# A change to a kernel

A Trainium2 kernel in raw Bass for eight cores. Each change is traced through the code before it is run; then its result is given, and at the end why.

## The inputs

The reference program's inputs, by name, type and shape, before any split over the cores:

~~~text
L0_attn_hidden_states: float32 [8, 256, 128]
L0_attn_W_qkv: float32 [2048, 128]
L0_attn_conv_w: float32 [2048, 1, 4]
L0_attn_W_z: float32 [1024, 128]
L0_attn_W_b: float32 [16, 128]
L0_attn_W_a: float32 [16, 128]
L0_attn_dt_bias: float32 [16]
L0_attn_A_log: float32 [16]
L0_attn_norm_weight: float32 [64]
L0_attn_W_out: float32 [128, 1024]
L0_ffn_Win: float32 [128, 64]
L0_ffn_bin_: float32 [64]
L0_ffn_W1: float32 [64, 16]
L0_ffn_b1: float32 [64, 16]
L0_ffn_W2: float32 [64, 16]
L0_ffn_b2: float32 [64]
L0_ffn_Wout: float32 [64, 128]
L0_ffn_bout: float32 [128]
L1_attn_Wq: float32 [16, 128, 64]
L1_attn_Wk: float32 [16, 128, 64]
L1_attn_Wv: float32 [16, 128, 64]
L1_attn_Wp: float32 [1024, 128]
L1_attn_bp: float32 [128]
L1_attn_rel_table: float32 [33, 16]
L1_ffn_Wg: float32 [128, 8]
L1_ffn_We: float32 [8, 128, 128]
L1_ffn_be: float32 [8, 128]
~~~

## The kernel

This version passes the check below. Parts that the changes do not touch are left out, as marked.

~~~python
from contextlib import ExitStack
import concourse.bass as bass
from concourse import mybir
ALU = mybir.AluOpType
ACT = mybir.ActivationFunctionType
F32 = mybir.dt.float32
AX_X = mybir.AxisListType.X
PART = 128
BANK = 512
TOKENS = 2 * PART
WIDTH = 128
LN_EPS = 1e-5
RMS_EPS = 1e-6
MASKED = -1e30
HEADS, KH, REP, DK, TAPS = 16, 8, 2, 64, 4
KEYS, VALS = KH * DK, HEADS * DK
QT, VT = KEYS // PART, VALS // PART
BLK = 3 * PART
CH = 32
# ... lines 20 to 32 stand in the diff
        self.tiles = [ctx.enter_context(nc.psum_tensor(f"bank{s}", [PART, BANK], F32)) for s in range(8)]
        self.filled_sem = [ctx.enter_context(nc.semaphore(f"bank{s}_filled")) for s in range(8)]
        self.used_sem = [ctx.enter_context(nc.semaphore(f"bank{s}_used")) for s in range(8)]
        self.products, self.finishes, self.place, self.turn = [0] * 8, [0] * 8, {}, 0
    def take(self, name, finishes=1):
        s, self.turn = self.turn, (self.turn + 1) % 8
        assert name not in self.place, name
        before = self.finishes[s]
        self.products[s] += 1
        self.finishes[s] += finishes
        self.place[name] = (s, self.products[s], before, self.finishes[s])
        return self.tiles[s]
    def tile(self, name):
        return self.tiles[self.place[name][0]]
    def filled(self, name):
        return self.filled_sem[self.place[name][0]]
    def used(self, name):
        return self.used_sem[self.place[name][0]]
    def free_at(self, name):
        s, _, before, _ = self.place[name]
        return self.used_sem[s], before
# ... lines 54 to 59 left out
class LayerNorm:
# ... lines 61 to 76 left out
    def run_output(self, dve, g, dst, src):
        dve.wait_ge(self.moments, 2 * g + 2)
        dve.wait_ge(self.roots, 2 * g + 2)
        return self.nc.vector.tensor_scalar(dst, src, self.mv[g][:, 0:1], self.rstd[g][:], ALU.subtract, ALU.mult)
def heads_of(ap, d=DK):
    return ap.rearrange("p (n d) -> p n d", d=d)
def sandwich(nc, ins, out):
    with ExitStack() as ctx:
        def sb(name, shape):
            return ctx.enter_context(nc.sbuf_tensor(name, shape, F32))
        def sem(name):
            return ctx.enter_context(nc.semaphore(name))
        def part_of(whole, at, *shape):
            size = 1
            for n in shape:
                size *= n
            flat_part = whole[:, at:at + size]
            if len(shape) == 1:
                return flat_part
            if len(shape) == 2:
                return flat_part.rearrange("p (a b) -> p a b", b=shape[1])
            return flat_part.rearrange("p (a b c) -> p a b c", b=shape[1], c=shape[2])
        banks = Banks(nc, ctx)
        starts, ones, eps = sb("starts", [PART, BLK]), sb("ones", [1, PART]), sb("eps", [PART, 2])
        ident = starts[:, 0:PART]
        before = sb("before", [PART, EXPERTS, EXPERTS])
        x_res = sb("x_res", [PART, 2, WIDTH])
        small, dt_A = sb("small", [PART, 8 * TAPS + 1]), sb("dt_A", [HEADS, 2])
        wqkv, wz, wba = sb("wqkv", [PART, 2 * KEYS + VALS]), sb("wz", [PART, VALS]), sb("wba", [PART, 2 * HEADS])
# ... lines 106 to 110 left out
        wq, wk, wv = part_of(wqkv, 0, AHEADS * AD), part_of(wqkv, AHEADS * AD, AHEADS * AD), wz
# ... lines 112 to 114 left out
        minus_A = sb("minus_A", [HEADS, 2])
        xn = sb("xn", [PART, 2, WIDTH])
        xnT_pad = sb("xnT_pad", [PART, TAPS - 1 + TOKENS])
        xnT = xnT_pad[:, TAPS - 1:]
        yk_yq = sb("yk_yq", [PART, 8 * TOKENS])
        yk, yq = part_of(yk_yq, 0, 4, TOKENS), part_of(yk_yq, 4 * TOKENS, 4, TOKENS)
        Y_tile = sb("Y_tile", [PART, 2, VALS])
        beta_exp, beta = sb("beta_exp", [PART, 2 * HEADS]), sb("beta", [PART, 2 * HEADS])
        a_row, gate = sb("a_row", [HEADS, TOKENS]), sb("gate", [HEADS, TOKENS])
        rows = sb("rows", [HEADS, BLK + TOKENS])
        chunk_rows, beta_ch = sb("chunk_rows", [PART, 2, CH]), sb("beta_ch", [PART, CH])
# ... lines 126 to 132 stand in the diff
        D, BK = part_of(D_tile, 0, HEADS, BLK), part_of(BK_tile, 0, HEADS, BLK)
        T_tiles, M_tiles = sb("T_tiles", [PART, 4 * HEADS * PART]), sb("M_tiles", [PART, 2 * HEADS * PART])
        TT, TB = ([part_of(T_tiles, (2 * n + g) * HEADS * PART, HEADS, PART) for g in range(2)] for n in range(2))
        wv_taps = part_of(M_tiles, 0, TAPS, VALS)
        MT = [part_of(M_tiles, g * HEADS * PART, HEADS, PART) for g in range(2)]
        V, Z = ([sb(f"{n}{g}", [PART, VALS]) for g in range(2)] for n in ("V", "Z"))
        U = V
        ssq, rms = ([sb(f"{n}{g}", [PART, HEADS]) for g in range(2)] for n in ("ssq", "rms"))
# ... lines 141 to 143 left out
        decay_dram = nc.dram_tensor("decay_dram", [HEADS, BLK], F32)
        chunk_dram = nc.dram_tensor("chunk_dram", [2, 2, HEADS, PART], F32)
        kk_dram = nc.dram_tensor("kk_dram", [2, KH, PART, CH], F32)
        T_dram, TB_dram = (nc.dram_tensor(n, [2, HEADS, NCH, CH, CH], F32) for n in ("T_dram", "TB_dram"))
# ... lines 148 to 150 left out
        hidden = [part_of(T_tiles, (2 + g) * HEADS * PART, TILES, PART) for g in range(2)]
        qT, kT, AV = ([part_of(D_tile, (2 * n + g) * 8 * PART, 8, PART) for g in range(2)] for n in range(3))
        probs = [part_of(yk_yq, i * 2 * TOKENS, 2, TOKENS) for i in range(AHEAD)]
        bias = part_of(BK_tile, 0, AHEADS, TOKENS)
        wp = part_of(BK_tile, AHEADS * TOKENS, AHEADS * AD)
        we = part_of(BK_tile, AHEADS * TOKENS + AHEADS * AD, EXPERTS * WIDTH)
        least = [sb(f"least{i}", [PART, 2]) for i in range(AHEAD)]
        sums, recip = ([sb(f"{n}{g}", [PART, AHEADS]) for g in range(2)] for n in ("sums", "recip"))
        PT = part_of(T_tiles, 0, AHEADS, TOKENS)
        AO, AOT = ([part_of(M_tiles, (2 * n + g) * AHEADS * AD, AHEADS * AD) for g in range(2)] for n in range(2))
# ... lines 161 to 169 left out
        made, zeroed = sem("constants_made"), sem("tiles_zeroed")
        in_x, in_small, in_k, in_q, in_v, in_z, in_out, in_ffn, in_table, in_attn, in_moe, in_bias, in_wp, in_we, in_taps = (
            sem(f"in_{n}") for n in ("x", "small", "k", "q", "v", "z", "out", "ffn", "table", "attn", "moe", "bias", "wp", "we", "taps"))
        normed = sem("normed")
        A_done, gate_steps, softplus, decays = sem("A_done"), sem("gate_steps"), sem("softplus"), sem("decays")
        beta_in, beta_steps = sem("beta_in"), sem("beta_steps")
        tapped, conv, silu = sem("tapped"), sem("conv"), sem("silu")
        v_scaled = sem("v_scaled")
        decay_out, decay_in, scanned = sem("decay_out"), [sem(f"decay_in{i}") for i in range(4)], sem("scanned")
# ... lines 179 to 185 stand in the diff
        gated, squared, summed, rooted, h_ready = (sem(n) for n in ("gated", "squared", "summed", "rooted", "h_ready"))
        res_delta, res_ffn, res_attn, res_moe = (sem(n) for n in ("res_delta", "res_ffn", "res_attn", "res_moe"))
        delta_out = sem("delta_out")
        ffn_prep, w2_scaled, bias_row, f_normed = sem("ffn_prep"), sem("w2_scaled"), sem("bias_row"), sem("f_normed")
        spread, bias_out = sem("table_spread"), sem("bias_out")
        a_normed, scored, exped, recips = sem("a_normed"), sem("scored"), sem("exped"), sem("recips")
        m_normed, gating, m_exped, mixing = sem("m_normed"), sem("gating"), sem("m_exped"), sem("mixing")
        stored = sem("stored")
        def half(h):
            return slice(h * BANK, (h + 1) * BANK)
        def head(n):
            return slice(n * DK, (n + 1) * DK)
        def near_cols(g, c):
            at = 2 * g * PART + c * CH
            return slice(at, at + CH)
        def pair(j):
            first = 4 * (j // 2) + j % 2
            return slice(first, first + 3, 2)
        DIAG = [slice(0, PART), slice(2 * PART, BLK)]
# ... lines 205 to 209 left out
        with nc.Block() as block:
            @block.tensor
            def _(pe):
                pe.wait_ge(made, 3)
                def transposed(name, src, n=1):
                    ps = banks.take(name)
                    pe.wait_ge(*banks.free_at(name))
                    for i in range(n):
                        last = nc.tensor.transpose(ps[:, i * PART:(i + 1) * PART], src[:, i * PART:(i + 1) * PART], ident)
                    last.then_inc(banks.filled(name), 1)
                def project(name, col):
                    ps = banks.take(name)
                    pe.wait_ge(*banks.free_at(name))
# ... lines 223 to 226 left out
                    last.then_inc(banks.filled(name), 1)
                ps = banks.take("xT")
                pe.wait_ge(*banks.free_at("xT"))
# ... lines 230 to 232 left out
                last.then_inc(banks.filled("xT"), 1)
# ... lines 234 to 238 left out
                ps = banks.take("beta")
                pe.wait_ge(*banks.free_at("beta"))
                for g in range(2):
                    last = nc.tensor.matmul(ps[:, g * HEADS:(g + 1) * HEADS], xnT[:, g * PART:(g + 1) * PART],
                                            wba[:, 0:HEADS], start=True, stop=True)
                last.then_inc(banks.filled("beta"), 1)
                ps = banks.take("rows")
                pe.wait_ge(*banks.free_at("rows"))
                nc.tensor.matmul(ps[0:HEADS, 0:TOKENS], wba[:, HEADS:2 * HEADS], xnT[:], start=True, stop=True)
                nc.tensor.matmul(ps[0:HEADS, TOKENS:2 * TOKENS], wba[:, 0:HEADS], xnT[:], start=True, stop=True
                                 ).then_inc(banks.filled("rows"), 1)
# ... lines 250 to 255 left out
                for i in range(4):
                    ps = banks.take(f"near{i}", finishes=4)
                    pe.wait_ge(*banks.free_at(f"near{i}"))
                    if i % 2 == 0:
                        pe.wait_ge(silu, i // 2 + 1)
                    for n in range(2):
                        k = keys(yk, pair(i).start + 2 * n)
                        for g in range(2):
                            at = (2 * n + g) * PART
                            cols = slice(g * PART, (g + 1) * PART)
                            last = nc.tensor.matmul(ps[:, at:at + PART], k[:, cols], k[:, cols], start=True, stop=True)
                    last.then_inc(banks.filled(f"near{i}"), 1)
                def values_in(g, h):
                    ps = banks.take(f"v{g}{h}")
                    pe.wait_ge(*banks.free_at(f"v{g}{h}"))
                    for tap in range(TAPS):
                        if g == 0 and h == 0:
                            pe.wait_ge(v_scaled, tap + 1)
                        at = g * PART + tap
                        last = nc.tensor.matmul(ps[:], xnT_pad[:, at:at + PART], wv_taps[:, tap, half(h)],
                                                start=(tap == 0), stop=(tap == TAPS - 1))
                    last.then_inc(banks.filled(f"v{g}{h}"), 1)
                def gate_z(g, h):
                    ps = banks.take(f"z{g}{h}")
                    pe.wait_ge(*banks.free_at(f"z{g}{h}"))
                    nc.tensor.matmul(ps[:], xnT[:, g * PART:(g + 1) * PART], wz[:, half(h)], start=True, stop=True
                                     ).then_inc(banks.filled(f"z{g}{h}"), 1)
# ... lines 283 to 285 left out
                pe.wait_ge(made, 8)
# ... lines 287 to 290 left out
                pe.wait_ge(*banks.free_at("ffn_bias"))
                nc.tensor.matmul(ps[0:1, 0:WIDTH], b2_col[:], wout_raw[:], start=True, stop=True
                                 ).then_inc(banks.filled("ffn_bias"), 1)
                def products(name, y, kh, parts):
                    ps = banks.take(f"{name}{kh}")
                    pe.wait_ge(*banks.free_at(f"{name}{kh}"))
# ... lines 297 to 301 left out
                    last.then_inc(banks.filled(f"{name}{kh}"), 1)
                for kh in range(KH):
                    products("kk", yk, kh, (0, 1))
                def each_head(name, h, left, right):
                    ps = banks.take(name)
                    pe.wait_ge(*banks.free_at(name))
# ... lines 308 to 310 left out
                    last.then_inc(banks.filled(name), 1)
                def far(g, i):
                    ps = banks.take(f"m{g}{i}")
                    pe.wait_ge(*banks.free_at(f"m{g}{i}"))
# ... lines 315 to 321 left out
                    last.then_inc(banks.filled(f"m{g}{i}"), 1)
# ... lines 323 to 339 left out
                def outputs(g, h):
                    ps = banks.take(f"o{g}{h}")
                    pe.wait_ge(*banks.free_at(f"o{g}{h}"))
# ... lines 343 to 345 left out
                    for n in range(HALF):
                        m = h * HALF + n
                        for j in range(g + 1):
                            at = (g + j) * PART
                            last = nc.tensor.matmul(ps[:, head(n)], BQ[:, m, at:at + PART], U[j][:, head(m)],
                                                    start=(j == 0), stop=(j == g))
                    last.then_inc(banks.filled(f"o{g}{h}"), 1)
# ... lines 353 to 356 left out
                def tail_out(g):
                    ps = banks.take(f"delta{g}")
                    pe.wait_ge(*banks.free_at(f"delta{g}"))
# ... lines 360 to 365 left out
                    last.then_inc(banks.filled(f"delta{g}"), 1)
# ... lines 367 to 400 left out
                def ffn(g):
                    pe.wait_ge(*banks.used_at(f"fT{g}"))
                    for i in range(2):
                        ps = banks.take(f"hid{g}{i}")
                        pe.wait_ge(*banks.free_at(f"hid{g}{i}"))
# ... lines 406 to 409 left out
                        last.then_inc(banks.filled(f"hid{g}{i}"), 1)
                    ps = banks.take(f"ffn{g}")
                    pe.wait_ge(*banks.free_at(f"ffn{g}"))
# ... lines 413 to 420 left out
                    last.then_inc(banks.filled(f"ffn{g}"), 1)
# ... lines 422 to 424 left out
                def attn_in(g):
                    pe.wait_ge(*banks.used_at(f"aT{g}"))
                    pe.wait_ge(in_attn, 16 * 4)
                    for i in range(2):
                        for name, w in (("aq", wq), ("ak", wk)):
                            ps = banks.take(f"{name}{g}{i}")
                            pe.wait_ge(*banks.free_at(f"{name}{g}{i}"))
                            for j in range(4):
                                c = (4 * i + j) * PART
                                last = nc.tensor.matmul(ps[:, j * PART:(j + 1) * PART], w[:, c:c + PART], axT[g][:],
                                                        start=True, stop=True)
                            last.then_inc(banks.filled(f"{name}{g}{i}"), 1)
                    for i in range(2):
                        ps = banks.take(f"av{g}{i}")
                        pe.wait_ge(*banks.free_at(f"av{g}{i}"))
# ... lines 440 to 460 stand in the diff
                        pe.wait_ge(exped, PAIRS * g + j + 1)
                        for e in range(2):
                            for b in range(g + 1):
                                c = slice(b * PART, (b + 1) * PART)
                                last = nc.tensor.transpose(ps[:, e * TOKENS + b * PART:e * TOKENS + (b + 1) * PART],
                                                           probs[j % AHEAD][:, e, c], ident)
                        last.then_inc(banks.filled(f"P{g}{j}"), 1)
                    def values(h):
                        ps = banks.take(f"pv{g}{h}")
                        pe.wait_ge(*banks.free_at(f"pv{g}{h}"))
                        for b in range(g + 1):
                            pe.wait_ge(*banks.used_at(f"av{b}{h}"))
                        for n in range(8):
                            m = 8 * h + n
                            if n % 4 < 2:
                                pe.wait_ge(*banks.used_at(f"P{g}{2 * (m // 4) + m % 2}"))
                            for b in range(g + 1):
                                last = nc.tensor.matmul(ps[:, head(n)], PT[:, m, b * PART:(b + 1) * PART],
# ... lines 479 to 491 stand in the diff
                        if j == 4:
                            if g == 1:
                                moe_experts(0)
                            values(0)
                    if g == 1:
                        moe_gates(0)
                    values(1)
                    if g == 1:
                        moe_shift(0)
                def attn_out(g):
# ... lines 502 to 505 left out
                    ps = banks.take(f"attn{g}")
                    pe.wait_ge(*banks.free_at(f"attn{g}"))
                    nc.tensor.matmul(ps[:, 0:WIDTH], ones[:], bp_row[:], start=True, stop=False)
                    for c in range(8):
                        if c % 4 == 0:
                            pe.wait_ge(*banks.used_at(f"oT{g}{c // 4}"))
                        at = slice(c * PART, (c + 1) * PART)
                        last = nc.tensor.matmul(ps[:, 0:WIDTH], AOT[g][:, at], wp[:, at], start=False, stop=(c == 7))
                    last.then_inc(banks.filled(f"attn{g}"), 1)
# ... lines 515 to 517 left out
                def moe_logits(g):
                    pe.wait_ge(in_moe, 32)
                    pe.wait_ge(*banks.used_at(f"mT{g}"))
                    ps = banks.take(f"logits{g}")
                    pe.wait_ge(*banks.free_at(f"logits{g}"))
                    nc.tensor.matmul(ps[:, 0:EXPERTS], mxT[g][:], wg[:], start=True, stop=True
                                     ).then_inc(banks.filled(f"logits{g}"), 1)
                def moe_experts(g):
                    pe.wait_ge(in_we, 16)
                    for i in range(2):
                        ps = banks.take(f"e{g}{i}")
                        pe.wait_ge(*banks.free_at(f"e{g}{i}"))
                        nc.tensor.matmul(ps[:], mxT[g][:], we[:, half(i)], start=True, stop=True
                                         ).then_inc(banks.filled(f"e{g}{i}"), 1)
# ... lines 532 to 534 left out
                def moe_gates(g):
                    ps = banks.take(f"gT{g}")
                    pe.wait_ge(*banks.free_at(f"gT{g}"))
                    pe.wait_ge(gating, GATING * (g + 1))
                    nc.tensor.matmul(ps[0:EXPERTS, 0:PART], gates[g][:], ident, start=True, stop=True
                                     ).then_inc(banks.filled(f"gT{g}"), 1)
                def moe_shift(g):
                    ps = banks.take(f"be{g}")
                    pe.wait_ge(*banks.free_at(f"be{g}"))
                    pe.wait_ge(*banks.used_at(f"gT{g}"))
                    nc.tensor.matmul(ps[:, 0:WIDTH], gatesT[g][:], be_rows[:], start=True, stop=True
                                     ).then_inc(banks.filled(f"be{g}"), 1)
# ... lines 547 to 557 left out
            def _(sp):
# ... lines 559 to 565 left out
                sp.dma_start(wv_taps.rearrange("p t c -> p (t c)"), ins["v_taps"].rearrange("t c -> (t c)").unsqueeze(0)
                             .to_broadcast([PART, TAPS * VALS])).then_inc(in_taps, 16)
# ... lines 568 to 573 left out
                for i, at in enumerate((0, BLK)):
                    sp.dma_start(chunk_dram[i].rearrange("g h n -> h g n"),
                                 rows[:, at:at + TOKENS].rearrange("h (g n) -> h g n", g=2)).then_inc(chunk_out, 16)
                sp.dma_start(decay_dram[:], rows[:, 0:BLK]).then_inc(decay_out, 16)
                sp.wait_ge(chunk_out, 32)
                for i in range(2):
                    sp.dma_start(chunk_rows[:, i, :], chunk_dram[i].rearrange("g h (c n) -> (g h c) n", n=CH)
                                 ).then_inc(chunk_in[i], 16)
                def spread_decays(i):
                    at = slice(4 * i, 4 * i + 4)
                    sp.dma_start(D[:, at, :], decay_dram[at, :].unsqueeze(0).to_broadcast([PART, 4, BLK])
                                 ).then_inc(decay_in[i], 16)
# ... lines 586 to 591 left out
                for g in range(2):
                    for r in range(REP):
                        at = (g * REP + r) * CH
                        sp.dma_start(B_ch[at:at + CH, :, :], kk_dram[g].rearrange("k (c j) i -> (k c) j i", j=CH)
# ... lines 596 to 607 left out
                sp.wait_ge(TB_made, 1)
                sp.dma_start(TB_dram[:].rearrange("g h c j i -> (g h c) j i"), TB_ch[:]).then_inc(TB_out, 16)
                sp.dma_start(T_dram[:].rearrange("g h c j i -> (g h c) j i"), T_ch[:]).then_inc(T_out, 16)
                sp.wait_ge(TB_out, 16)
                def spread_chunks(dst, src, g, arrived):
                    for c in range(NCH):
                        at = slice(c * CH, (c + 1) * CH)
                        sp.dma_start(dst[g][at, :, at], src[g, :, c].rearrange("h j i -> j h i")).then_inc(arrived[g], 16)
# ... lines 616 to 621 left out
                sp.dma_start(by_distance_dram[:], by_distance[:].unsqueeze(1).to_broadcast([AHEADS, PART, SPAN])
# ... lines 623 to 637 left out
            def _(pool):
# ... lines 639 to 641 left out
                nc.gpsimd.memset(starts[:], 0.0).then_inc(made, 1)
                pool.wait_ge(made, 1)
                for at in (0, 2 * PART):
                    nc.gpsimd.affine_select(starts[:, at:at + PART], starts[:, at:at + PART], pattern=[[-1, PART]],
                                            compare_op=ALU.not_equal, fill=1.0, base=0, channel_multiplier=1
                                            ).then_inc(made, 1)
                nc.gpsimd.memset(rows[:, PART * 2:PART * 2 + 1], 0.0).then_inc(made, 1)
                nc.gpsimd.memset(eye_chunk[:], 0.0).then_inc(made, 1)
                nc.gpsimd.memset(decay_ch[:], 0.0).then_inc(made, 1)
                pool.wait_ge(made, 6)
                nc.gpsimd.affine_select(eye_chunk[:], eye_chunk[:], pattern=[[1, CH], [-1, CH]],
                                        compare_op=ALU.not_equal, fill=1.0, base=0, channel_multiplier=0).then_inc(made, 1)
                pool.wait_ge(made, 7)
                nc.gpsimd.memset(xnT_pad[:, 0:TAPS - 1], 0.0).then_inc(made, 1)
                nc.gpsimd.tensor_copy(T_ch[:], eye_chunk[:]).then_inc(made, 1)
                pool.wait_ge(in_v, 16)
                pool.wait_ge(in_taps, 16)
                for tap in range(TAPS):
                    if tap == 1:
                        pool.wait_ge(gate_steps, 5)
# ... lines 662 to 683 stand in the diff
                    for c in range(NCH):
                        nc.gpsimd.memset(BK[c * CH:(c + 1) * CH, :, near_cols(g, c)], 0.0).then_inc(near_zeroed, 1)
                unscale, first = float(AD) ** 0.5, TOKENS - 1 - MAX_REL
                nc.gpsimd.memset(by_distance[:, TOKENS:SPAN], MASKED * unscale).then_inc(spread, 1)
                pool.wait_ge(in_table, 16)
                nc.gpsimd.tensor_scalar(by_distance[:, first:TOKENS], table[:], unscale, None, ALU.mult).then_inc(spread, 1)
                nc.gpsimd.tensor_scalar(by_distance[:, 0:first], table[:, 0:1].to_broadcast([AHEADS, first]), unscale,
                                        None, ALU.mult).then_inc(spread, 1)
                pool.wait_ge(near_zeroed, 2 * NCH)
                pool.wait_ge(in_ffn, 16 * 6)
                nc.gpsimd.tensor_tensor(w2_out[:], w2_out[:], ffn_cols[:, 2, :].unsqueeze(2)
                                        .to_broadcast([PART, TILES, WIDTH]), ALU.mult).then_inc(w2_scaled, 1)
                pool.wait_ge(w2_scaled, 1)
                nc.gpsimd.memset(before[:], 1.0).then_inc(made, 1)
                pool.wait_ge(made, 10)
                nc.gpsimd.affine_select(before[:], before[:], pattern=[[1, EXPERTS], [-1, EXPERTS]],
                                        compare_op=ALU.is_gt, fill=0.0, base=0, channel_multiplier=0).then_inc(made, 1)
            @block.scalar
            def _(act):
                act.preload_act_table_set("natural_log_exp_and_others")
                act.wait_ge(made, 1)
# ... lines 705 to 728 left out
                nc.scalar.activation(beta_exp[:], banks.tile("beta")[:, 0:2 * HEADS], ACT.Exp, scale=-1.0
# ... lines 730 to 733 left out
                nc.scalar.activation(a_row[:], ps[0:HEADS, 0:TOKENS], ACT.Identity, bias=dt_A[:, 0:1]).then_inc(gate_steps, 1)
# ... lines 735 to 746 left out
                nc.scalar.activation(rows[:, BLK:], ps[0:HEADS, TOKENS:2 * TOKENS], ACT.Exp, scale=-1.0
# ... lines 748 to 752 left out
                act.wait_ge(made, 4)
# ... lines 754 to 756 left out
                def keep_near(i, c):
                    act.wait_ge(*banks.filled_at(f"near{i}"))
                    at = slice(c * CH, (c + 1) * CH)
                    src = banks.tile(f"near{i}")[at, :].rearrange("p (n g i) -> p g n i", n=2, g=2)[:, :, :, at]
                    nc.scalar.activation(kk_near[at, :, pair(i), :], src, ACT.Copy).then_inc(banks.used(f"near{i}"), 1)
# ... lines 762 to 769 left out
                act.wait_ge(made, 6)
                nc.scalar.activation(decay_ch[:, :, 1:CH], chunk_rows[:, 0, 1:CH].unsqueeze(1)
                                     .to_broadcast([PART, CH, CH - 1]), ACT.Copy).then_inc(decay_spread, 1)
# ... lines 773 to 790 left out
                act.wait_ge(made, 3)
                for t in TB + TT:
                    nc.scalar.activation(t[:], ident.unsqueeze(1).to_broadcast([PART, HEADS, PART]), ACT.Copy, scale=0.0
# ... lines 794 to 805 left out
                def roots(g):
                    for h in range(2):
                        act.wait_ge(summed, 2 * g + h + 1)
                        at = slice(h * HALF, (h + 1) * HALF)
                        nc.scalar.activation(rms[g][:, at], ssq[g][:, at], ACT.Ln, bias=eps[:, 1:2]).then_inc(rooted, 1)
                        act.wait_ge(rooted, 4 * g + 2 * h + 1)
                        nc.scalar.activation(rms[g][:, at], rms[g][:, at], ACT.Exp, scale=-0.5).then_inc(rooted, 1)
# ... lines 813 to 838 left out
                def attn_in(g):
                    for i in range(2):
                        evacuate(f"aq{g}{i}", four(qT[g][:, 4 * i:4 * i + 4, :]))
                    evacuate(f"av{g}1", four(AV[g][:, 4:8, :]))
                def scores(g):
                    def exps(j):
                        act.wait_ge(scored, PAIRS * g + j + 1)
                        for e in range(2):
                            piece = probs[j % AHEAD][:, e, 0:(g + 1) * PART]
                            last = nc.scalar.activation(piece, piece, ACT.Exp, scale=-1.0, bias=least[j % AHEAD][:, e:e + 1],
                                                        accum_out=sums[g][:, pair(j).start + 2 * e:pair(j).start + 2 * e + 1])
                        last.then_inc(exped, 1)
                    def keep(j):
                        act.wait_ge(*banks.filled_at(f"P{g}{j}"))
                        cols = slice(0, (g + 1) * PART)
                        nc.scalar.activation(PT[:, pair(j), cols], banks.tile(f"P{g}{j}")[:]
                                             .rearrange("p (e n) -> p e n", e=2)[:, :, cols], ACT.Copy
                                             ).then_inc(banks.used(f"P{g}{j}"), 1)
                    if g == 1:
                        act.wait_ge(*banks.filled_at("pv01"))
                    for j in range(AHEAD - 1):
                        exps(j)
                    for j in range(PAIRS):
                        if j + AHEAD - 1 < PAIRS:
                            exps(j + AHEAD - 1)
                        if g == 1 and j == 0:
                            moe_pre(0)
                        keep(j)
                        if g == 1 and j == 1:
                            moe_norm(0)
                        if g == 1 and j == 3:
                            moe_exp(0)
                    if g == 1:
                        moe_gates(0)
                def attn_out(g):
                    evacuate(f"oT{g}0", AOT[g][:, half(0)])
                    if g == 1:
                        moe_out(0)
                    evacuate(f"oT{g}1", AOT[g][:, half(1)])
                def attn_add(g):
                    norm_ao.run_root(act, g)
                def moe_pre(g):
                    norm_m.run_root(act, g)
# ... lines 882 to 906 left out
            def _(dve):
# ... lines 908 to 913 left out
                def convolve(name, n, y, j0, tile):
                    dve.wait_ge(tapped, n)
                    ps = banks.tile(name)
                    for back_by in range(1, TAPS):
                        for j in range(2):
# ... lines 919 to 922 left out
                            last = nc.vector.scalar_tensor_tensor(
                                dst, ps[:, j * TOKENS:(j + 1) * TOKENS - back_by], small[:, tap:tap + 1], dst, ALU.mult, ALU.add)
# ... lines 925 to 931 left out
                nc.vector.tensor_scalar(beta_exp[:], beta_exp[:], 1.0, None, ALU.add).then_inc(beta_steps, 1)
                dve.wait_ge(beta_steps, 1)
                nc.vector.reciprocal(beta[:], beta_exp[:]).then_inc(beta_steps, 1)
                def keep_near(i):
                    dve.wait_ge(*banks.filled_at(f"near{i}"))
                    for c in (0, 2):
                        at = slice(c * CH, (c + 1) * CH)
                        src = banks.tile(f"near{i}")[at, :].rearrange("p (n g i) -> p g n i", n=2, g=2)[:, :, :, at]
                        nc.vector.tensor_copy(kk_near[at, :, pair(i), :], src).then_inc(banks.used(f"near{i}"), 1)
# ... lines 941 to 945 left out
                nc.vector.tensor_scalar(beta_ch[:], chunk_rows[:, 1, :], 1.0, None, ALU.add).then_inc(beta_steps, 1)
                dve.wait_ge(beta_steps, 3)
                nc.vector.reciprocal(beta_ch[:], beta_ch[:]).then_inc(beta_steps, 1)
                dve.wait_ge(made, 7)
                def flat(t):
                    return t[:].rearrange("p j i -> p (j i)")
                over_i = beta_ch[:].unsqueeze(2).to_broadcast([PART, CH, CH])
                dve.wait_ge(decay_spread, 1)
                nc.vector.tensor_tensor_scan(flat(D_ch), flat(decay_ch), flat(eye_chunk), 0.0, ALU.mult, ALU.add
                                             ).then_inc(chunk_steps, 1)
                dve.wait_ge(beta_steps, 4)
                dve.wait_ge(chunk_steps, 1)
                nc.vector.tensor_tensor(D_ch[:], D_ch[:], over_i, ALU.mult).then_inc(chunk_steps, 1)
# ... lines 959 to 973 stand in the diff
                        dve.wait_ge(dve_solve, n)
                    nc.vector.tensor_tensor(part, B_ch[:, r, r + 1:CH].unsqueeze(1).to_broadcast(size),
                                            T_ch[:, 0:size[1], r].unsqueeze(2).to_broadcast(size), ALU.mult
                                            ).then_inc(dve_solve, 1)
                    n += 1
                    dve.wait_ge(dve_solve, n)
# ... lines 980 to 987 stand in the diff
                dve.wait_ge(*banks.used_at("ffn_bias"))
                dve.sem_inc(bias_row)
                def decayed(dst, name, kh, cols):
                    dve.wait_ge(scanned, KH + kh + 1)
                    dve.wait_ge(*banks.filled_at(f"{name}{kh}"))
                    size = [PART, REP, cols.stop - cols.start]
                    both = slice(kh, kh + KH + 1, KH)
                    return nc.vector.tensor_tensor(dst[:, both, cols], banks.tile(f"{name}{kh}")[:, cols].unsqueeze(1)
                                                   .to_broadcast(size), D[:, both, cols], ALU.mult)
                for kh in range(KH):
                    decayed(BK, "kk", kh, DIAG[0]).then_inc(beta_steps, 1)
                for kh in range(KH):
                    decayed(BK, "kk", kh, slice(PART, BLK)).then_inc(beta_steps, 1)
                    dve.wait_ge(beta_steps, 4 + KH + kh + 1)
                    dve.sem_inc(banks.used(f"kk{kh}"))
                def subtract(dst, src, name, h):
                    dve.wait_ge(*banks.filled_at(name))
                    nc.vector.tensor_tensor(dst[:, half(h)], src[:, half(h)], banks.tile(name)[:], ALU.subtract
                                            ).then_inc(banks.used(name), 1)
                def round_of(g, r, h):
                    dve.wait_ge(*banks.used_at(f"v{g}{h}"))
                    subtract(Y[g], V[g], f"y{g}{r}{h}", h)
                def solved(g, h):
                    name = f"u{g}{h}"
                    dve.wait_ge(*banks.filled_at(name))
                    at = g * HEADS + h * HALF
                    nc.vector.tensor_tensor(heads_of(U[g][:, half(h)]), heads_of(banks.tile(name)[:]),
                                            beta[:, at:at + HALF].unsqueeze(2).to_broadcast([PART, HALF, DK]), ALU.mult
                                            ).then_inc(banks.used(name), 1)
                def queries(kh):
                    decayed(BQ, "kq", kh, slice(0, BLK)).then_inc(banks.used(f"kq{kh}"), 1)
                def outputs(g):
                    for h in range(2):
# ... lines 1021 to 1023 left out
                        nc.vector.scalar_tensor_tensor(Z[g][:, half(h)], banks.tile(name)[:], float(DK) ** -0.5,
                                                       Z[g][:, half(h)], ALU.mult, ALU.mult).then_inc(banks.used(name), 1)
                        dve.wait_ge(*banks.used_at(name))
                        dve.sem_inc(gated)
                def sum_squares(g):
                    for h in range(2):
                        dve.wait_ge(squared, 2 * g + h + 1)
                        nc.vector.tensor_reduce(ssq[g][:, h * HALF:(h + 1) * HALF], heads_of(SQ[g][:, half(h)]), AX_X,
                                                ALU.add).then_inc(summed, 1)
                def scale_heads(g):
                    for h in range(2):
                        dve.wait_ge(rooted, 4 * g + 2 * h + 2)
                        at = slice(h * HALF, (h + 1) * HALF)
                        nc.vector.tensor_tensor(heads_of(Z[g][:, half(h)]), heads_of(Z[g][:, half(h)]),
                                                rms[g][:, at].unsqueeze(2).to_broadcast([PART, HALF, DK]), ALU.mult
                                                ).then_inc(h_ready, 1)
                def add_norm(norm, g, name, res):
# ... lines 1041 to 1045 left out
                    nc.vector.tensor_tensor(x_res[:, g, :], x_res[:, g, :], delta[g][:], ALU.add).then_inc(res, 1)
# ... lines 1047 to 1057 left out
                for h in range(2):
                    dve.wait_ge(*banks.used_at(f"v1{h}"))
                    subtract(V[1], V[1], f"b{h}", h)
# ... lines 1061 to 1081 left out
                nc.vector.tensor_tensor(ffn_shift[:], ffn_cols[:, 3, :], ffn_cols[:, 0, :], ALU.mult).then_inc(ffn_prep, 1)
                dve.wait_ge(ffn_prep, 1)
                nc.vector.tensor_tensor(ffn_shift[:], ffn_shift[:], ffn_cols[:, 1, :], ALU.add).then_inc(ffn_prep, 1)
# ... lines 1085 to 1098 left out
                def attn_in(g):
                    for i in range(2):
                        keep(f"ak{g}{i}", kT[g][:, 4 * i:4 * i + 4, :])
                    keep(f"av{g}0", AV[g][:, 0:4, :])
                def scores(g):
                    dve.wait_ge(in_bias, 16)
                    cols = (g + 1) * PART
                    def finish(j):
                        name = f"s{g}{j}"
                        dve.wait_ge(*banks.filled_at(name))
                        if j >= AHEAD:
                            dve.wait_ge(*banks.filled_at(f"P{g}{j - AHEAD}"))
                        elif g == 1:
                            dve.wait_ge(*banks.filled_at(f"P0{PAIRS - 1}"))
                        for e in range(2):
                            last = nc.vector.tensor_tensor_reduce(
                                probs[j % AHEAD][:, e, 0:cols], banks.tile(name)[:, e * TOKENS:e * TOKENS + cols],
                                bias[:, pair(j).start + 2 * e, TOKENS - cols:TOKENS], -float(AD) ** -0.5, -MASKED, ALU.add, ALU.min,
                                least[j % AHEAD][:, e:e + 1])
# ... lines 1118 to 1120 left out
                    def normalise(h):
                        dve.wait_ge(exped, PAIRS * g + 4 * h + 4)
                        heads = slice(8 * h, 8 * h + 8)
                        nc.vector.reciprocal(recip[g][:, heads], sums[g][:, heads]).then_inc(recips, 1)
                        name = f"pv{g}{h}"
                        dve.wait_ge(recips, 2 * g + h + 1)
                        dve.wait_ge(*banks.filled_at(name))
                        nc.vector.tensor_tensor(heads_of(AO[g][:, half(h)]), heads_of(banks.tile(name)[:]),
                                                recip[g][:, heads].unsqueeze(2).to_broadcast([PART, 8, AD]), ALU.mult
                                                ).then_inc(banks.used(name), 1)
                    for j in range(PAIRS):
                        finish(j)
                        if g == 1 and j == 2:
                            moe_pre(0)
                        if g == 1 and j == 4:
                            moe_top(0)
                        if g == 1 and j == 5:
                            moe_probs(0)
                        if g == 1 and j == 6:
                            moe_ranks(0)
                    if g == 1:
                        moe_mix(0, 0)
                    normalise(0)
                    if g == 1:
                        moe_mix(0, 1)
# ... lines 1146 to 1159 left out
                def moe_top(g):
# ... lines 1161 to 1163 left out
                    nc.vector.tensor_scalar(prob[g][:], logits, row_max[g][:], None, ALU.subtract
                                            ).then_inc(banks.used(f"logits{g}"), 1)
                def moe_probs(g):
                    dve.wait_ge(m_exped, g + 1)
                    step(nc.vector.tensor_reduce(row_sum[g][:], prob[g][:], AX_X, ALU.add))
                    step(nc.vector.reciprocal(row_sum[g][:], row_sum[g][:]))
                    step(nc.vector.tensor_scalar(prob[g][:], prob[g][:], row_sum[g][:], None, ALU.mult))
                def moe_ranks(g):
                    square = [PART, EXPERTS, EXPERTS]
                    mine, other = prob[g][:].unsqueeze(2).to_broadcast(square), prob[g][:].unsqueeze(1).to_broadcast(square)
                    step(nc.vector.tensor_tensor(equal[g][:], other, mine, ALU.is_equal))
                    dve.wait_ge(made, 11)
                    step(nc.vector.tensor_tensor(equal[g][:], equal[g][:], before[:], ALU.mult))
                    step(nc.vector.tensor_tensor(above[g][:], other, mine, ALU.is_gt))
                    step(nc.vector.tensor_tensor(above[g][:], above[g][:], equal[g][:], ALU.add))
                    step(nc.vector.tensor_reduce(rank[g][:], above[g][:], AX_X, ALU.add))
                    step(nc.vector.scalar_tensor_tensor(chosen[g][:], rank[g][:], float(TOP), prob[g][:], ALU.is_lt, ALU.mult))
                    step(nc.vector.tensor_reduce(row_sum[g][:], chosen[g][:], AX_X, ALU.add))
                    step(nc.vector.reciprocal(row_sum[g][:], row_sum[g][:]))
                    step(nc.vector.tensor_scalar(gates[g][:], chosen[g][:], row_sum[g][:], None, ALU.mult))
                def moe_mix(g, i):
                    done = 8 * g
                    dve.wait_ge(*banks.filled_at(f"e{g}{i}"))
                    for e in range(4 * i, 4 * i + 4):
                        expert = banks.tile(f"e{g}{i}")[:, (e % 4) * WIDTH:(e % 4 + 1) * WIDTH]
                        dst, share = mixed[g][e % 2][:], gates[g][:, e:e + 1]
                        if e < 2:
                            last = nc.vector.tensor_scalar(dst, expert, share, None, ALU.mult)
                        else:
                            dve.wait_ge(mixing, done + e - 1)
                            last = nc.vector.scalar_tensor_tensor(dst, expert, share, dst, ALU.mult, ALU.add)
# ... lines 1195 to 1197 left out
                def moe_out(g):
                    dve.wait_ge(*banks.filled_at(f"be{g}"))
                    total = mixed[g][0]
                    nc.vector.tensor_tensor(total[:], total[:], banks.tile(f"be{g}")[:, 0:WIDTH], ALU.add
                                            ).then_inc(banks.used(f"be{g}"), 1)
                    dve.wait_ge(*banks.used_at(f"be{g}"))
                    nc.vector.tensor_tensor(total[:], total[:], mixed[g][1][:], ALU.add).then_inc(delta_out, 1)
# ... lines 1205 to 1208 left out
                    nc.vector.tensor_tensor(x_res[:, g, :], x_res[:, g, :], delta[g][:], ALU.add).then_inc(res_moe, 1)
# ... lines 1210 to 1221 left out
def laid_out(np, a):
# ... lines 1223 to 1228 left out
    v_rows = by_rep(wqkv[2 * KEYS:].reshape(HEADS, -1)).reshape(VALS, WIDTH)
    conv = a[pre + "conv_w"].reshape(-1, TAPS)
    taps = conv[:2 * KEYS].reshape(8, PART, TAPS).transpose(1, 0, 2).reshape(PART, 8 * TAPS)
    v_taps = by_rep(conv[2 * KEYS:].reshape(HEADS, -1)).reshape(VALS, TAPS).T
    norm = np.tile(a[pre + "norm_weight"], 2)[:, None]
    W_b, W_a = by_rep(a[pre + "W_b"]), by_rep(a[pre + "W_a"])
    W_z = by_rep(a[pre + "W_z"].reshape(HEADS, -1)).reshape(VALS, WIDTH)
# ... lines 1236 to 1271 left out
~~~

## The check

Each version is built for the chip and then run in the instruction-level simulator with its race detector on. The run must end, and the outputs must be finite and agree with the reference within bounds. A version can fail by a data race, a semaphore race, a deadlock, NaN or inf, wrong values, a read of memory that it has not written, or a refusal by the build. The simulator fills memory that was never written with NaN and refuses most reads of bytes that still belong to an earlier tile. The race detector takes semaphore waits and drains, with what follows from them, as order. Queue order serves between TensorE's matmuls and transposes, except in the row-tile case below; on another engine it does not order a compute instruction's write after an earlier compute instruction's read, whatever the distance. It also counts as data races, when nothing orders them, two engines on one PSUM bank and 32-partition quadrant, reads included; two matmuls from different row tiles of one tiling mode into one bank and quadrant; and two Pool instructions in which different Q7 cores both read or both write the same 16 partitions, the cores being counted from each operand's start partition. A wait on an engine's compute instruction covers its earlier compute instructions. Most reads of SBUF or PSUM bytes last written under another tensor's name are refused, padding included.

## Change 1, to the kernel above

~~~diff
--- before.py
+++ after.py
@@ -20,13 +20,12 @@
 NCH = PART // CH
 ROUNDS = NCH - 1
 HALF = HEADS // 2
-DVE_COLS = 5
 MIDS, INNER = 64, 16
 TILES = MIDS * INNER // PART
 AHEADS, AD, MAX_REL = 16, 64, 16
 PAIRS = AHEADS // 2
 SPAN = TOKENS + PART
-AHEAD = 3
+AHEAD = 4
 EXPERTS, TOP = 8, 2
 class Banks:
     def __init__(self, nc, ctx):
@@ -126,7 +125,7 @@
         chunk_tiles = sb("chunk_tiles", [PART, HEADS * BLK])
         eye_chunk, T_ch, decay_ch, D_ch, B_ch = (part_of(chunk_tiles, n * CH * CH, CH, CH) for n in range(5))
         TB_ch = decay_ch
-        prod_dve, prod_pool = (part_of(chunk_tiles, 5 * CH * CH + n * CH * CH // 4, CH * CH // 4) for n in range(2))
+        prod_dve = part_of(chunk_tiles, 5 * CH * CH, CH * CH // 2)
         kk_near = part_of(chunk_tiles, 5 * CH * CH + CH * CH // 2, 2, KH, CH)
         BQ = part_of(chunk_tiles, 0, HEADS, BLK)
         D_tile, BK_tile = sb("D", [PART, HEADS * BLK]), sb("BK", [PART, HEADS * BLK])
@@ -179,7 +178,7 @@
         chunk_out, chunk_in = sem("chunk_out"), [sem(f"chunk_in{i}") for i in range(2)]
         decay_spread, chunk_steps = sem("decay_spread"), sem("chunk_steps")
         near, kk_out, kk_in = sem("kk_near_done"), sem("kk_out"), sem("kk_in")
-        B_made, dve_solve, pool_solve, TB_made = sem("B_made"), sem("dve_solve"), sem("pool_solve"), sem("TB_made")
+        B_made, dve_solve, TB_made = sem("B_made"), sem("dve_solve"), sem("TB_made")
         T_out, TB_out = sem("T_out"), sem("TB_out")
         TB_in, TT_in = ([sem(f"{n}_in{g}") for g in range(2)] for n in ("TB", "TT"))
         near_zeroed, scaled = sem("near_zeroed"), sem("wout_scaled")
@@ -440,21 +439,25 @@
                         nc.tensor.matmul(ps[:], axT[g][:], wv[:, half(i)], start=True, stop=True
                                          ).then_inc(banks.filled(f"av{g}{i}"), 1)
                 def scores(g):
-                    def score(j):
+                    def score_two(j):
                         if j % 4 == 0:
                             for b in range(g + 1):
                                 pe.wait_ge(*banks.used_at(f"ak{b}{j // 4}"))
                             pe.wait_ge(*banks.used_at(f"aq{g}{j // 4}"))
-                        ps = banks.take(f"s{g}{j}")
-                        pe.wait_ge(*banks.free_at(f"s{g}{j}"))
+                        for i in (j, j + 1):
+                            banks.take(f"s{g}{i}")
+                        for i in (j, j + 1):
+                            pe.wait_ge(*banks.free_at(f"s{g}{i}"))
                         for e in range(2):
-                            tile, r = divmod(pair(j).start + 2 * e, 2)
-                            at = slice(r * AD, (r + 1) * AD)
                             for b in range(g + 1):
                                 c = e * TOKENS + b * PART
-                                last = nc.tensor.matmul(ps[:, c:c + PART], qT[g][at, tile, :], kT[b][at, tile, :],
-                                                        start=True, stop=True)
-                        last.then_inc(banks.filled(f"s{g}{j}"), 1)
+                                for i in (j, j + 1):
+                                    tile, r = divmod(pair(i).start + 2 * e, 2)
+                                    at = slice(r * AD, (r + 1) * AD)
+                                    last = nc.tensor.matmul(banks.tile(f"s{g}{i}")[:, c:c + PART], qT[g][at, tile, :],
+                                                            kT[b][at, tile, :], start=True, stop=True)
+                                    if e == 1 and b == g:
+                                        last.then_inc(banks.filled(f"s{g}{i}"), 1)
                     def turn(j):
                         ps = banks.take(f"P{g}{j}")
                         pe.wait_ge(*banks.free_at(f"P{g}{j}"))
@@ -479,13 +482,14 @@
                                                         AV[b][:].rearrange("p j n -> p (j n)")[:, head(m)],
                                                         start=(b == 0), stop=(b == g))
                         last.then_inc(banks.filled(f"pv{g}{h}"), 1)
-                    for j in range(AHEAD):
-                        score(j)
-                    for j in range(PAIRS):
+                    for j in range(0, AHEAD, 2):
+                        score_two(j)
+                    for j in range(0, PAIRS, 2):
                         turn(j)
+                        turn(j + 1)
                         if j + AHEAD < PAIRS:
-                            score(j + AHEAD)
-                        if g == 1 and j == 1:
+                            score_two(j + AHEAD)
+                        if g == 1 and j == 0:
                             moe_norm(0)
                         if g == 1 and j == 2:
                             moe_logits(0)
@@ -662,22 +666,6 @@
                         nc.gpsimd.tensor_tensor(gate[:], gate[:], a_row[:], ALU.add).then_inc(softplus, 1)
                     nc.gpsimd.tensor_tensor(wv_taps[:, tap, :], wv_taps[:, tap, :], wqkv[:, 2 * KEYS:], ALU.mult
                                             ).then_inc(v_scaled, 1)
-                pool.wait_ge(made, 9)
-                pool.wait_ge(B_made, 1)
-                n = 0
-                for r in range(DVE_COLS, CH - 1):
-                    size = [PART, r + 1 - DVE_COLS, CH - 1 - r]
-                    part = prod_pool[:, 0:size[1] * size[2]].rearrange("p (j i) -> p j i", j=size[1])
-                    below = T_ch[:, DVE_COLS:r + 1, r + 1:CH]
-                    if n:
-                        pool.wait_ge(pool_solve, n)
-                    nc.gpsimd.tensor_tensor(part, B_ch[:, r, r + 1:CH].unsqueeze(1).to_broadcast(size),
-                                            T_ch[:, DVE_COLS:r + 1, r].unsqueeze(2).to_broadcast(size), ALU.mult
-                                            ).then_inc(pool_solve, 1)
-                    n += 1
-                    pool.wait_ge(pool_solve, n)
-                    nc.gpsimd.tensor_tensor(below, below, part, ALU.subtract).then_inc(pool_solve, 1)
-                    n += 1
                 for g in range(2):
                     for kh in range(KH):
                         pool.wait_ge(beta_steps, 4 + (kh + 1 if g == 0 else KH + kh + 1))
@@ -959,15 +947,11 @@
                 dve.wait_ge(kk_in, 64)
                 dve.wait_ge(chunk_steps, 2)
                 nc.vector.tensor_tensor(B_ch[:], B_ch[:], D_ch[:], ALU.mult).then_inc(B_made, 1)
-                for n in range(HEADS):
-                    dve.wait_ge(decay_in[n // 4], 16)
-                    nc.vector.tensor_tensor_scan(D[:, n, :], D[:, n, :], starts[:], 0.0, ALU.mult, ALU.add
-                                                 ).then_inc(scanned, 1)
                 dve.wait_ge(B_made, 1)
                 dve.wait_ge(made, 9)
                 n = 0
                 for r in range(CH - 1):
-                    size = [PART, min(r + 1, DVE_COLS), CH - 1 - r]
+                    size = [PART, r + 1, CH - 1 - r]
                     part = prod_dve[:, 0:size[1] * size[2]].rearrange("p (j i) -> p j i", j=size[1])
                     below = T_ch[:, 0:size[1], r + 1:CH]
                     if n:
@@ -980,8 +964,11 @@
                     nc.vector.tensor_tensor(below, below, part, ALU.subtract).then_inc(dve_solve, 1)
                     n += 1
                 dve.wait_ge(dve_solve, n)
-                dve.wait_ge(pool_solve, 2 * (CH - 1 - DVE_COLS))
                 nc.vector.tensor_tensor(TB_ch[:], T_ch[:].rearrange("p j i -> p i j"), over_i, ALU.mult).then_inc(TB_made, 1)
+                for n in range(HEADS):
+                    dve.wait_ge(decay_in[n // 4], 16)
+                    nc.vector.tensor_tensor_scan(D[:, n, :], D[:, n, :], starts[:], 0.0, ALU.mult, ALU.add
+                                                 ).then_inc(scanned, 1)
                 dve.wait_ge(*banks.filled_at("ffn_bias"))
                 nc.vector.tensor_tensor(out_bias[:], banks.tile("ffn_bias")[0:1, 0:WIDTH], bout_row[:], ALU.add
                                         ).then_inc(banks.used("ffn_bias"), 1)
~~~

### Trace

1. Hunks in order.
- Constants: `DVE_COLS` goes, `AHEAD` 3 to 4. This sets the slots of `probs`, the `least` tiles and the look-ahead of DVE, ACT and PE.
- `prod_dve` grows to 512 columns and `prod_pool` goes.
- Semaphore `pool_solve` goes.
- PE `score(j)` becomes `score_two(j)`, which interleaves two banks.
- The PE loop runs in steps of 2, with `moe_norm(0)` at j == 0 instead of 1.
- The Pool part of the chunk solve goes, with its waits on `made` 9, `B_made` 1 and `pool_solve`.
- The DVE head scans move after the solve, which now covers all columns. The `pool_solve` wait goes.

2. Space and slots. `probs` slot i starts at i*2*256, so four slots fill 0..2047 of `yk_yq`, which has 8*256 = 2048 columns. `least` gains one [128, 2] tile, 8 bytes per partition. The new slot 3 lies over columns 1536..2047, the last half of `yq`. Its printed matmul readers are the `kq` products, and DVE's `queries` waits on their banks through `decayed` long before attention. Any other view of those columns would be in omitted lines. The printed part closes.

3. Does the larger solve overflow `prod_dve`? The size is (r+1)*(31-r): 31 at r=0, 256 at r=15, 31 at r=30. The region holds 512 and ends at 5*1024+512, where `kk_near` starts. It fits.

4. Are the solve steps ordered? At r=0 the product raises `dve_solve` to 1, DVE waits for 1, and the subtraction makes it 2. At r=1 `if n:` waits for 2. At r=30 the counts are 61 and 62, and `dve.wait_ge(dve_solve, n)` waits for 62 before `TB_ch` is written. `TB_ch` is `decay_ch`, whose scan reader was waited for by `chunk_steps` 1. `T_ch` comes from Pool under `made` 9, which DVE still waits for. All of T_ch's columns are now updated by DVE, so the dropped `pool_solve` wait has no producer left to cover.

5. Does dropping Pool's `made` 9 wait disturb `made`? The later `memset(before[:], 1.0).then_inc(made, 1)` follows Pool waits on `beta_steps`, which DVE raises past 4 only after its own `dve.wait_ge(made, 9)`. The ninth increment is therefore in by then. Closed by that chain. The moved scans still precede the `decayed` calls, which wait on `scanned`, and their inputs wait on `decay_in`.

6. Row tiles in `score_two(0)`: i=0 has `pair(0).start` 0, heads 0 and 2, r=0, partitions 0..63. i=1 has heads 1 and 3, r=1, partitions 64..127. For i=4, heads 8 and 10 give r=0; for i=7, heads 13 and 15 give r=1. Each bank receives one row tile only, and i and i+1 take neighbouring banks. `free_at` is waited for on both before the first matmul. The increment sits on e=1, b=g, the last matmul of each bank. No row-tile conflict inside a bank.

7. Bank rotation for g=0, numbered from the first take: s0..s3 = 0..3, P0 P1 = 4, 5, s4 s5 = 6, 7, P2 P3 = 8, 9 (banks of s0, s1), s6 s7 = 10, 11 (of s2, s3), P4 P5 = 12, 13 (of P0, P1), pv0 = 14 (of s4), P6 = 15 (of s5), P7 = 16, pv1 = 17. P3 needs `exped` 4. ACT runs exps(0), exps(1), exps(2), then exps(3) before keep(0), and DVE's finish(3) needs only s3, issued at the start. finish(4) waits for P0, finish(7) for P3. exps(7) comes before keep(4). With no expert work between, g=0 runs through.

8. WAR on `probs` and `least`: finish(4) rewrites slot 0 after `filled_at("P00")`. That transpose waited for `exped` 1, so both ACT's use and PE's read are over. In g=1, j = 0..3 wait for P07. This holds.

9. Group g=1, where the expert work is mixed in. The ACT order before the change was exps(0), exps(1), then at j=0 exps(2), `moe_pre(0)`, keep(0). With `AHEAD = 4` it is exps(0), exps(1), exps(2), then exps(3), `moe_pre(0)`, keep(0). exps(3) begins with `act.wait_ge(scored, PAIRS * g + j + 1)` = 12, which DVE's fourth finish of this group supplies.

10. The DVE order is unchanged: finish(0), finish(1), finish(2), then `if g == 1 and j == 2: moe_pre(0)`, then finish(3). Does DVE's `moe_pre(0)` need anything from ACT's `moe_pre(0)`? ACT's version is `norm_m.run_root(act, g)`, which makes the roots. The printed LayerNorm output is a DVE instruction behind `dve.wait_ge(self.roots, 2 * g + 2)`.

11. DVE's `moe_pre` body is left out, so its place for `run_output` has to be derived. PE's logits need `mxT`, hence the transpose in `moe_norm(0)`, hence the normalised rows. DVE's `moe_top(0)` at j=4 consumes the logits. The only expert call on DVE before it is `moe_pre(0)`. Only three lines of `moe_top` are unprinted before the subtraction, and they must cover the bank wait, the name `logits` and `row_max`. That leaves `moe_pre` as the natural home of statistics and output. The body itself remains unseen.

12. Following that: DVE stands in `moe_pre(0)` at the wait for `roots` 2. ACT would raise it in `moe_pre(0)` but stands in exps(3) waiting for `scored` 12. finish(3) on DVE is behind `moe_pre(0)`. Each queue is in order, so neither wait can be met: a cycle of two engines. In the earlier version ACT stood only on `scored` 11, from finish(2), which DVE runs just before `moe_pre(0)`, so the cycle is new.

13. Could PE release it? s10..s13 are issued at once, and P0..P2 of g=1 follow `exped` 9 to 11, but none of these raises `scored` or `roots`. PE also stops at `moe_norm(0)`, whose input comes from DVE. Nothing outside breaks the loop.

14. Weighing: the solve, the scans, the `probs` ring and the paired score matmuls close. The look-ahead moves ACT's fourth exponential ahead of the root that DVE's norm needs before it can make that fourth score. The stall would be certain on every schedule, resting on one inferred line in DVE's `moe_pre`. The expected result is a deadlock in attention for g=1.

Verdict before the run: it deadlocks (chance of passing: 8 in 100).

### Result

The version deadlocked.

~~~text
DeadlockException: Deadlock detected!
simulate(): machine quiescent with 18 timeline(s) still parked — deadlock:
  Core 0: DVE waits for ACT, ACT waits for DVE.
  Core 0: DVE is stuck at I-2072 (TensorScalarPtr, kernel.py:79): n_moe_roots (Sem129) is 0 and must be >= 2. ACT I-1413 (Activation, kernel.py:73) would add 1, but comes 2 
~~~

## Trying a fix

Step 12 found it: DVE I-2072 needs `n_moe_roots` 2, has 0; ACT I-1413's increment is behind exps(3). The message is cut after "comes 2". `moe_pre(0)` must precede exps(3). Likewise `moe_exp(0)` must precede exps(6): finish(6) follows `moe_probs(0)`, which awaits `m_exped` 1.

~~~diff
--- before.py
+++ after.py
@@ -848,12 +848,12 @@
                         exps(j)
                     for j in range(PAIRS):
+                        if g == 1 and j == 0:
+                            moe_pre(0)
                         if j + AHEAD - 1 < PAIRS:
                             exps(j + AHEAD - 1)
-                        if g == 1 and j == 0:
-                            moe_pre(0)
                         keep(j)
                         if g == 1 and j == 1:
                             moe_norm(0)
-                        if g == 1 and j == 3:
+                        if g == 1 and j == 2:
                             moe_exp(0)
                     if g == 1:
~~~

ACT now runs exps(2), `moe_pre(0)`, exps(3), and later exps(5), keep(2), `moe_exp(0)`, exps(6). The scores awaited before each expert call precede DVE's matching stop, so both cycles open. The logits need only keep(1) and `moe_norm(0)`, and P2 is turned before them. No count or space changes. The remaining risk lies in unprinted bodies, the bank rotation they share, and races that the deadlock hid; a pass is likely. Chance of passing: 86 in 100.

The patched version passed the check.

The run confirms that the patched program ends with correct outputs; the patched version was not run on a chip. The patch cures both cycles and keeps `AHEAD = 4`; no run tested either move alone. It gives up exps(3) ahead of `moe_pre(0)` and exps(6) ahead of `moe_exp(0)`. "must precede" is false twice: DVE's calls could follow finish(3) and finish(6). "need only" omits `in_moe` 32, turn(3) with its `exped` 12, and score_two(6), which PE also issues before the logits. The second cycle rests on `moe_exp`'s left-out body.

## Why change 1 failed

The deciding rule, that each engine takes its stream in order, is in the Trainium skill's "PSUM — Partial Sum Buffer": the ScalarE and VectorE queues are strict FIFO. With `AHEAD = 3`, the exponentials in front of ACT's `moe_pre(0)` and `moe_exp(0)` were exps(2) and exps(5), whose scores DVE makes before it stops. A chip would hang too; not run.

The trace in hindsight. The forecast was right. Step 12 decided it, with the counts 12 and 11 from steps 9 and 12.

Step 13 is false in "P0..P2 of g=1 follow `exped` 9 to 11": PE's `moe_norm(0)` comes after `turn(0)`, `turn(1)` and `score_two(4)`, so if PE stops there, as the step says, only P0 and P1 have been issued, on `exped` 9 and 10.

Steps 11 and 13 rested on left-out bodies. The message confirms that DVE is parked on the roots wait of the expert norm; that this wait is inside `moe_pre(0)` follows because `moe_pre(0)` is the only expert call on DVE before `finish(3)`. The PE stop stays unconfirmed.

Step 2 is false in calling the `kq` products printed readers of `yq`: the PE call that issues them is left out, and only DVE's use of their banks in `queries` is printed. The slot's reuse was therefore closed on an inferred reader; the result does not turn on it.

Omission: the trace ended at the first cycle and missed the one between `exps(6)` and `moe_probs(0)`, which the patched version removes.

To carry over. When a look-ahead constant moves one engine's waits earlier, list each engine's queue around every piece of work interleaved at a fixed trip, and check each pair of cross waits again. Continue past the first cycle found, since here two of the interleaved handoffs each had one.
